# A change to a kernel

A Trainium2 kernel in raw Bass. Each change is traced through the code before it is run; then its result is given, and at the end why.

## The inputs

From the reference program:

~~~python
kernel_name = 'mk_vit_tower_d2_tok_img1024_r4_707bb9'
~~~

The reference program's inputs, by name, type and shape:

~~~text
x: float32 [16, 256, 256, 1]
L0_tok_Wa: float32 [1024, 1]
L0_tok_ba: float32 [1]
L0_tok_Wd1: float32 [3072, 3]
L0_tok_bd1: float32 [3]
L0_tok_Wd2: float32 [12288, 3]
L0_tok_bd2: float32 [3]
L0_tok_Wd3: float32 [49152, 3]
L0_tok_bd3: float32 [3]
L0_attn_Wq: float32 [256, 256]
L0_attn_bq: float32 [256]
L0_attn_Wk: float32 [256, 256]
L0_attn_bk: float32 [256]
L0_attn_Wv: float32 [256, 256]
L0_attn_bv: float32 [256]
L0_ffn_gate_w: float32 [8, 256]
L0_ffn_gate_b: float32 [8]
L0_ffn_w1: float32 [8, 256, 1024]
L0_ffn_b1: float32 [8, 1024]
L0_ffn_w3: float32 [8, 256, 1024]
L0_ffn_b3: float32 [8, 1024]
L0_ffn_w2: float32 [8, 512, 256]
L0_ffn_b2: float32 [8, 256]
L0_ffn_sw1: float32 [256, 1024]
L0_ffn_sb1: float32 [1024]
L0_ffn_sw3: float32 [256, 1024]
L0_ffn_sb3: float32 [1024]
L0_ffn_sw2: float32 [512, 256]
L0_ffn_sb2: float32 [256]
L1_attn_ln1_g: float32 [256]
L1_attn_ln1_b: float32 [256]
L1_attn_ln2_g: float32 [256]
L1_attn_ln2_b: float32 [256]
L1_attn_time_decay: float32 [256]
L1_attn_time_first: float32 [256]
L1_attn_time_mix_k: float32 [256]
L1_attn_time_mix_v: float32 [256]
L1_attn_time_mix_r: float32 [256]
L1_attn_att_Wk: float32 [256, 256]
L1_attn_att_Wv: float32 [256, 256]
L1_attn_att_Wr: float32 [256, 256]
L1_attn_att_Wo: float32 [256, 256]
L1_attn_cm_k: float32 [256]
L1_attn_cm_r: float32 [256]
L1_attn_ffn_Wk: float32 [1024, 256]
L1_attn_ffn_Wr: float32 [256, 256]
L1_attn_ffn_Wv: float32 [256, 1024]
L1_ffn_w_up: float32 [1024, 256]
L1_ffn_w_down: float32 [256, 1024]
~~~

## The kernel

This version passes the check below. Parts that the changes do not touch are left out, as marked.

~~~python
from contextlib import ExitStack
import concourse.bass as bass
from concourse import mybir
F32 = mybir.dt.float32
F32R = mybir.dt.float32r
ALU = mybir.AluOpType
ACT = mybir.ActivationFunctionType
AX = mybir.AxisListType
P = 128
B, S, D = 16, 256, 256
KT = D // P
NT = B * S // P
BT = 4
NB = NT // BT
BLK = BT * P
BI = BLK // S
TI = S // P
XS = S + 2
LN_EPS = 1e-5
E, TOPK, I = 8, 2, 512
# ... lines 21 to 26 stand in the diff
    return bass.ds(start, size)
class Chip:
    def __init__(self, nc, ctx):
        self.nc, self.ctx = nc, ctx
        self.h = ctx.enter_context(nc.sbuf_tensor("h", [P, NT, D], F32))
        self.mv = ctx.enter_context(nc.sbuf_tensor("mean_var", [P, NT, 2], F32))
        self.ident = ctx.enter_context(nc.sbuf_tensor("ident", [P, P], F32))
# ... lines 34 to 60 left out
def split_matmuls(pe, out, weights, moving, first=True, last=True):
    n = len(weights)
    for k in range(n):
# ... lines 64 to 66 left out
        mm = pe.matmul(out, w_lo, m_hi, start=False, stop=(last and k == n - 1))
# ... lines 68 to 72 left out
    def sem(name):
        taken.append(nc.alloc_semaphore(name))
        return taken[-1]
    return sem
def wavelet_stage(chip, x, wd, wa, bias, h_rows, consts):
# ... lines 78 to 81 left out
    with ExitStack() as ctx:
        def sb(name, shape, dt=F32):
            return ctx.enter_context(nc.sbuf_tensor(name, shape, dt))
        sem = stage_semaphores(nc, ctx)
# ... lines 86 to 120 left out
        with nc.Block() as block:
# ... lines 122 to 143 left out
            def _(pool):
                for q in range(NQ):
                    pool.wait_ge(s_half, q + 1)
                    out = img[:, q].rearrange("p (r two) c -> p r two c", two=2)
                    pool.tensor_tensor(out[:, :, 0], lo_out[:, q % 2], hi_out[:, q % 2], ALU.add).then_inc(s_row, 1)
                    pool.tensor_tensor(out[:, :, 1], lo_out[:, q % 2], hi_out[:, q % 2], ALU.subtract).then_inc(s_row, 1)
            @block.tensor
            def _(pe):
                pe.wait_ge(s_const, n_const)
                pe.wait_ge(s_parts, 1)
                pe.matmul(sums[:, :], group[:, :], parts[:].rearrange("p q w -> p (q w)"), start=True, stop=True).then_inc(s_sums, 1)
            @block.scalar
            def _(act):
                act.wait_ge(s_logit, 1)
                act.activation(wts[:, :, 0:9], logits[:, :, 0:9], ACT.Exp).then_inc(s_exp, 1)
                act.activation(wts[:, :, 9:10], logits[:, :, 9:10], ACT.Sigmoid).then_inc(s_exp, 1)
            @block.vector
            def _(dve):
# ... lines 162 to 272 left out
                step(dve.memset(chip.x_hi[:, :, :, 0:1].bitcast(F32), 0.0))
# ... lines 274 to 280 stand in the diff
    Q, K, V = 0, 1, 2
    ORDER = (K, V, Q)
    with ExitStack() as ctx:
        def sb(name, shape, dt=F32):
            return ctx.enter_context(nc.sbuf_tensor(name, shape, dt))
        def ps(name, shape):
            return ctx.enter_context(nc.psum_tensor(name, shape, F32))
        sem = stage_semaphores(nc, ctx)
# ... lines 289 to 291 left out
        tri = sb("tri", [P, P])
        ones = sb("ones", [P, P])
# ... lines 294 to 297 left out
        rstd = sb("rstd", [P, NT])
        eps = sb("eps", [P, 1])
        zeros = sb("zeros", [P, D])
        p_t = ps("p_t", [P, BLK])
# ... lines 302 to 312 left out
        s_xn = sem("xn_ready")
        s_tr = sem("transposed")
# ... lines 315 to 328 left out
        s_zeroed = sem("slots_zeroed")
# ... lines 330 to 341 left out
        s_y = sem("y_ready")
# ... lines 343 to 345 left out
        with nc.sbuf_tensor("w_raw", [P, 3, KT, D], F32) as w_raw, nc.sbuf_tensor("fourier", [P, KT, NF], F32) as fourier, \
                nc.sbuf_tensor("inv_raw", [P, 2, D], F32) as inv_raw, nc.sbuf_tensor("b_raw", [P, KT, 4], F32) as b_raw, \
                nc.sbuf_tensor("alt_cols", [P, P], F32) as alt_cols, nc.Block() as block:
            @block.sync
            def _(sp):
                for dst, src in ((w_raw[:], a["w_qkv"].rearrange("(w k p) d -> p w k d", w=3, p=P)),
                                 (fourier[:], a["fourier"].rearrange("(k p) f -> p k f", p=P)),
                                 (inv_raw[:], a["inverse"].rearrange("(k p) d -> p k d", p=P)),
                                 (b_raw[:], a["b_qkv"].rearrange("(k p) w -> p k w", p=P)),
                                 (alt_cols[:], a["alt_cols"]), (alt_row[:], a["alt_row"]),
                                 (tri[:], a["tri"]), (ones[:], a["ones"])):
                    sp.dma_start(dst, src).then_inc(s_ld, 16)
            @block.tensor
            def _(pe):
                pe.wait_ge(s_ld, 16 * 8)
                for n in range(3 * KT):
# ... lines 362 to 365 left out
                    for k in range(KT):
                        mm = pe.matmul(out, w_raw[:, w, k, mt * P:(mt + 1) * P], fourier[:, k], start=(k == 0), stop=(k == KT - 1))
                    mm.then_inc(s_wf, 1)
                for part in range(3):
                    for k in range(KT):
                        lhs = alt_cols[:, :] if part == 2 else fourier[:, k, part * P:(part + 1) * P]
                        mm = pe.matmul(p_n[:, 4 * part:4 * part + 4], lhs, b_raw[:, k], start=(k == 0), stop=(k == KT - 1))
                mm.then_inc(s_wf, 1)
            @block.scalar
            def _(act):
                act.wait_ge(s_var, 1)
                act.activation(rstd[:, :], rstd[:, :], ACT.Sqrt).then_inc(s_std, 1)
# ... lines 378 to 398 left out
        xn = sb("xn", [P, BT, D])
# ... lines 400 to 412 left out
        with nc.Block() as block:
# ... lines 414 to 421 stand in the diff
                    if kt == 0:
                        pe.wait_ge(s_xn, BT * (i + 1))
                    if kt or not first:
                        pe.wait_ge(s_lo, KT * i + kt)
                    for t in range(BT):
                        mm = pe.transpose(p_t[:, t * P:(t + 1) * P], xn[:, t, kt * P:(kt + 1) * P], chip.ident[:, :])
                    mm.then_inc(s_tr, 1)
                def nyquist(i, first=False):
# ... lines 430 to 432 left out
                    for t in range(BT):
                        for k in range(KT):
                            mm = pe.matmul(p_n[:, 4 * t:4 * t + 4], x_full[:, k, t * P:(t + 1) * P], w_nyq[:, k], start=(k == 0), stop=(k == KT - 1))
                    mm.then_inc(s_nq, 1)
# ... lines 437 to 687 left out
class Routing:
# ... lines 689 to 698 stand in the diff
            return ctx.enter_context(nc.sbuf_tensor(name, shape, dt))
        def ps(name, shape):
# ... lines 701 to 707 stand in the diff
        before = sb("before", [P, E, E])
        tri = sb("tri_g", [P, P])
# ... lines 710 to 715 stand in the diff
        red = sb("red", [P, NT])
# ... lines 717 to 722 left out
        slots = sb("slots", [P, E, NT])
        fits = sb("fits", [P, E, NT // BT])
        blocks = sb("blocks", [P, E])
        last = sb("last_block", [P, E])
        base = sb("first_block", [P, E])
        pick = sb("pick", [P, NT, E])
# ... lines 729 to 731 left out
        p_t = [ps(f"p_t_g{k}", [P, BLK]) for k in range(KT)]
# ... lines 733 to 738 left out
        s_xn = sem("g_xn_ready")
        s_keep = sem("g_xn_kept")
        s_xa = sem("g_later_set")
        s_tr = sem("g_transposed")
# ... lines 743 to 748 left out
        s_mx = sem("gate_max_taken")
# ... lines 750 to 764 stand in the diff
                pe.wait_ge(s_ready, 1)
                def transposes(i, first=False):
                    pe.wait_ge(s_xn, BT * (i + 1))
                    if not first:
# ... lines 769 to 775 stand in the diff
                    if not first:
                        pe.wait_ge(s_sc, i)
                    for t in range(BT):
                        for k in range(KT):
                            mm = pe.matmul(p_g[:, t], x_full[:, parity, k, t * P:(t + 1) * P], w_gate[:, k], start=(k == 0), stop=(k == KT - 1))
                    mm.then_inc(s_gt, 1)
                transposes(0, first=True)
                transposes(1)
                gates(0, 0, first=True)
                with pe.Fori(0, NB // 2 - 1, 1) as n:
                    transposes(2 * n + 2)
                    gates(2 * n + 1, 1)
                    transposes(2 * n + 3)
                    gates(2 * n + 2, 0)
                gates(NB - 1, 1)
                pe.wait_ge(s_sel, 1)
                picked = chosen[:].rearrange("p e t -> p (e t)")
                pe.matmul(p_n[:, 0], tri[:, :], picked, start=True, stop=True)
                pe.matmul(p_n[:, 1], ones[:, :], picked, start=True, stop=True).then_inc(s_cnt, 1)
            @block.scalar
            def _(act):
                act.wait_ge(s_var, 1)
                act.activation(rstd[:, :], rstd[:, :], ACT.Sqrt).then_inc(s_std, 1)
                def rows(i, parity, first=False):
                    if not first:
                        act.wait_ge(s_gt, i - 1)
                    for kt in range(KT):
                        act.wait_ge(s_tr, KT * i + kt + 1)
                        act.activation(chip.x_block(chip.x_hi, kt, i), p_t[kt][:, :].rearrange("p (b s) -> p b s", b=BI), ACT.Copy).then_inc(s_hi, 1)
                        act.activation(x_full[:, parity, kt], p_t[kt][:, :], ACT.Copy).then_inc(s_xf, 1)
# ... lines 806 to 813 left out
            def _(pool):
# ... lines 815 to 823 stand in the diff
                dve.wait_ge(s_std, 1)
                dve.reciprocal(rstd[:, :], rstd[:, :]).then_inc(s_ready, 1)
                dve.wait_ge(s_ready, 1)
# ... lines 827 to 835 stand in the diff
                        dve.wait_ge(s_xf, KT * i + kt + 1)
                        dve.tensor_tensor(chip.x_block(chip.x_lo, kt, i), p_t[kt][:, :].rearrange("p (b s) -> p b s", b=BI),
# ... lines 838 to 852 left out
                def chain(ins):
                    nonlocal n
                    n += 1
                    ins.then_inc(s_ch, 1)
                    dve.wait_ge(s_ch, n)
# ... lines 858 to 874 left out
                dve.tensor_scalar(chosen[:].rearrange("p e t -> p t e"), rank[:], TOPK - 0.5, None, ALU.is_lt).then_inc(s_sel, 1)
# ... lines 876 to 889 left out
                chain(dve.tensor_scalar(last[:, :], base[:, :], float(BLK), -1.0, ALU.mult, ALU.add))
                chain(dve.tensor_tensor(upto[:], upto[:], total[:], ALU.subtract))
                chain(dve.tensor_tensor(slots[:], upto[:], p_n[:, 0].rearrange("p (e t) -> p e t", e=E), ALU.add))
# ... lines 893 to 899 stand in the diff
                chain(dve.tensor_copy(route.slot[:], slot_f[:]))
class ExpertBuffers:
    def __init__(self, nc, ctx, tag):
        def sb(name, shape, dt=F32):
            return ctx.enter_context(nc.sbuf_tensor(name + tag, shape, dt))
        def ps(name, shape):
            return ctx.enter_context(nc.psum_tensor(name + tag, shape, F32))
# ... lines 907 to 937 left out
def pe_half(pe, u, s, n, j, hf, x, first):
    if not (first and j == 0):
        pe.wait_ge(s.st, 2 * NJ * n + 2 * j + hf - 1)
    for q, out in ((2 * hf, u.p1[hf]), (2 * hf + 1, u.p3[hf])):
        mm = split_matmuls(pe, out[:, :], [(u.w13_hi[:, j, k, q * P:(q + 1) * P], u.w13_lo[:, j, k, q * P:(q + 1) * P]) for k in range(KT)], x)
    mm.then_inc(s.ph, 1)
def pe_down(pe, u, s, n, j, first=False, splits=None):
# ... lines 945 to 949 left out
    for t in range(BT):
# ... lines 951 to 953 left out
        mm = pe.matmul(u.p_y[:, t], lo, u.w2_hi[:, j], start=False, stop=(j == NJ - 1), skip_group_check=True)
    mm.then_inc(s.w2[j], 1)
def pe_tile(pe, u, s, n, j, x, first=False, splits=None):
# ... lines 957 to 962 left out
def act_high(act, u, s, n, j, first=False):
# ... lines 964 to 967 left out
def act_tile(act, u, s, n, j, bias, first=False, second=False):
    for hf in range(2):
# ... lines 970 to 973 left out
        if hf == 0:
# ... lines 975 to 981 left out
            act.activation(u.sg[:, :], u.g[:, :], ACT.Sigmoid, scale=SWIGLU_ALPHA).then_inc(s.sg, 1)
# ... lines 983 to 985 left out
def dve_tile(dve, u, s, n, j, bias, first=False):
# ... lines 987 to 1004 left out
# ... lines 1005 to 1011 stand in the diff
        u = ExpertBuffers(nc, ctx, "_s")
        s = ExpertSems(sem, "_s")
        b13 = ctx.enter_context(nc.sbuf_tensor("b13_s", [P, 4 * NJ], F32))
        b2 = ctx.enter_context(nc.sbuf_tensor("b2_s", [P, 1, D], F32))
# ... lines 1016 to 1022 stand in the diff
            chunks.append((u.w2_hi[:].rearrange("p j d -> p (j d)"), u.w2_lo[:].rearrange("p j d -> p (j d)"), a["w2"][E * P:(E + 1) * P, :]))
            @block.sync
            def _(sp):
                sp.dma_start(b13[:, :], a["b13"][E * P:(E + 1) * P, :]).then_inc(s_ld, 16)
                sp.dma_start(b2[:, 0], a["b_out"][E * P:(E + 1) * P, :]).then_inc(s_ld, 16)
                for j, (_, _, src) in enumerate(chunks):
                    if j:
                        sp.wait_ge(s.c13, j)
                    sp.wait_ge(s_ld, 16 * (j + 2))
                    sp.dma_start(raw[:, :], src).then_inc(s_ld, 16)
            @block.scalar
            def _(act):
                for j, (hi, _, _) in enumerate(chunks):
                    act.wait_ge(s_ld, 48 + 16 * j)
                    act.activation(hi, raw[:, :], ACT.Copy).then_inc(s_hi, 1)
            @block.vector
            def _(dve):
                for j, (hi, lo, _) in enumerate(chunks):
                    dve.wait_ge(s_hi, j + 1)
                    dve.tensor_tensor(lo, raw[:, :], hi.bitcast(F32), ALU.subtract).then_inc(s.c13 if j < NJ else s.c2, 1)
# ... lines 1043 to 1053 stand in the diff
                def body(i, first=False):
                    x = [(chip.x_block(chip.x_hi, k, i), chip.x_block(chip.x_lo, k, i)) for k in range(KT)]
                    for j in range(NJ):
                        pe_tile(pe, u, s, i, j, x, first)
# ... lines 1058 to 1073 left out
            def _(dve):
# ... lines 1075 to 1083 left out
                def body(i, first=False):
                    for j in range(NJ):
                        dve_tile(dve, u, s, i, j, bias, first)
                        if j == LAG - 1 and not first:
                            results(i - 1)
                body(0, first=True)
                with dve.Fori(1, NB, 1) as i:
# ... lines 1091 to 1097 stand in the diff
            return ctx.enter_context(nc.sbuf_tensor(name, shape, dt))
        sem = stage_semaphores(nc, ctx)
        u = ExpertBuffers(nc, ctx, "_r")
        s = ExpertSems(sem, "_r")
        w13_raw = sb("w13_raw", [P, NJ, KT, 4 * P])
# ... lines 1103 to 1114 stand in the diff
        s_h13 = sem("w13_hi_ready")
        s_h2 = sem("w2_hi_ready")
# ... lines 1117 to 1133 stand in the diff
                        sp.dma_start(w13_raw[:, j], a["w13"][ds((e * NJ + j) * P, P), :].rearrange("p (k c) -> p k c", k=KT)).then_inc(s_r13[j], 16)
                def load_w2(n, first=False):
                    e = expert_of(n)
                    if not first:
                        sp.wait_ge(s.c2, n)
                        sp.wait_ge(s.st, 2 * NJ * (n - 1) + 1)
# ... lines 1140 to 1208 stand in the diff
            def _(act):
                def high13(n, j, first=False):
# ... lines 1211 to 1213 left out
                    act.activation(u.w13_hi[:, j], w13_raw[:, j], ACT.Copy).then_inc(s_h13, 1)
                def high2(n):
                    act.wait_ge(s_r2, 16 * (n + 1))
                    act.activation(u.w2_hi[:], w2_raw[:], ACT.Copy).then_inc(s_h2, 1)
                def rows(n):
# ... lines 1219 to 1230 stand in the diff
                        if not last:
                            high13(n + 1, j)
                        if j == 1 and not last:
# ... lines 1234 to 1240 left out
                with act.Fori(2, NRB - 1, 1) as n:
# ... lines 1242 to 1247 stand in the diff
                    for kt in range(KT):
                        dve.wait_ge(s_xh, KT * n + kt + 1)
                        dve.tensor_tensor(x_lo[:, kt, ds(n % 2, 1)], p_t[kt][:, :].unsqueeze(1), x_hi[:, kt, ds(n % 2, 1)].bitcast(F32),
                                          ALU.subtract).then_inc(s_xl, 1)
# ... lines 1252 to 1258 stand in the diff
                    def bias(j, q):
# ... lines 1260 to 1276 left out
                dve_low(dve, u, s, NRB - 1, NJ - 1)
                results(NRB - 1, 0)
def ring_block(part, kt, i, first=1):
# ... lines 1280 to 1290 stand in the diff
        def ps(name, shape):
            return ctx.enter_context(nc.psum_tensor(name, shape, F32))
        sem = stage_semaphores(nc, ctx)
# ... lines 1294 to 1302 left out
        rstd = sb("rstd1", [P, 2, NT])
        offset = sb("offset1", [P, NT])
        s_vec = sem("vectors_loaded")
        s_pd = sem("mix_prep_dve")
# ... lines 1307 to 1331 stand in the diff
                act.activation(decay[:, :], vecs[:, :, 5], ACT.Exp).then_inc(s_pa, 1)
                act.wait_ge(s_bs, 2)
                act.activation(rstd[:], rstd[:], ACT.Sqrt).then_inc(s_pa, 1)
            @block.vector
            def _(dve):
                h_stats.start(dve)
                dve.wait_ge(s_vec, 48)
                dve.tensor_scalar(one_m[:], vecs[:, :, 0:KV], -1.0, 1.0, ALU.mult, ALU.add).then_inc(s_pd, 1)
# ... lines 1340 to 1342 left out
                for k in range(KT):
                    for v in range(KV):
                        dve.tensor_scalar(w_f[:, k, 0, v], w_raw[:, k, v], vecs[:, k, v:v + 1], None, ALU.mult).then_inc(s_pd, 1)
                        dve.tensor_scalar(w_f[:, k, 1, v], w_raw[:, k, v], one_m[:, k, v:v + 1], None, ALU.mult).then_inc(s_pd, 1)
                n = 3 + 2 * KT * KV
                dve.wait_ge(s_pd, n)
                dve.tensor_copy(wm_hi[:].rearrange("p k m v d -> p (k m v d)"), w_f[:].rearrange("p k m v d -> p (k m v d)")).then_inc(s_pd, 1)
                dve.tensor_copy(wo_hi[:], wo_raw[:]).then_inc(s_pd, 1)
                dve.wait_ge(s_pd, n + 2)
                dve.tensor_tensor(wm_lo[:].rearrange("p k m v d -> p (k m v d)"), w_f[:].rearrange("p k m v d -> p (k m v d)"),
                                  wm_hi[:].bitcast(F32).rearrange("p k m v d -> p (k m v d)"), ALU.subtract).then_inc(s_pd, 1)
# ... lines 1354 to 1369 stand in the diff
                dve.scalar_tensor_tensor(out=rstd[:, 1], in0=rstd[:, 0], scalar=LN_EPS, in1=chip.mv[:, :, 1], op0=ALU.mult, op1=ALU.add).then_inc(s_bs, 1)
                dve.wait_ge(s_pa, 2)
                dve.reciprocal(rstd[:], rstd[:]).then_inc(s_pd, 1)
                dve.wait_ge(s_pd, n + 6)
                dve.scalar_tensor_tensor(out=offset[:, :], in0=chip.mv[:, :, 0], scalar=-1.0, in1=rstd[:, 0], op0=ALU.mult, op1=ALU.mult).then_inc(s_pd, 1)
        def pair(name, shape):
            return [sb(f"{name}{m}", shape) for m in range(KT)]
        xn = sb("xn1", [P, BT, D])
# ... lines 1378 to 1380 left out
        keep, add = pair("keep", [P, BLK]), pair("add", [P, BLK])
# ... lines 1382 to 1386 left out
        p_t = [ps(f"p_t1_{k}", [P, BLK]) for k in range(KT)]
# ... lines 1388 to 1390 left out
        s_xn = sem("xn1_ready")
        s_tr = sem("transposed1")
# ... lines 1393 to 1417 left out
        s_y = sem("wo_applied")
# ... lines 1419 to 1452 left out
                def body(i, first=False, ahead=2):
                    projections(i, (4, 5))
                    if ahead >= 2:
                        transposes(i + 2)
                    if ahead >= 1:
                        projections(i + 1, (0, 1, 2, 3))
                    outputs(i, first)
# ... lines 1460 to 1648 left out
        def sb(name, shape, dt=F32):
            return ctx.enter_context(nc.sbuf_tensor(name, shape, dt))
        def ps(name, shape):
            return ctx.enter_context(nc.psum_tensor(name, shape, F32))
        sem = stage_semaphores(nc, ctx)
# ... lines 1654 to 1661 left out
        rstd = sb("rstd2", [P, NT])
# ... lines 1663 to 1669 left out
            def _(sp):
                for dst, src in ((vecs[:], a["cm_vecs"].rearrange("(k p) v -> p k v", p=P)),
                                 (wr_raw[:], a["w_r2"].rearrange("(k p) o -> p k o", p=P)),
                                 (wk_raw[:], a["w_k2"].rearrange("(k p) o -> p k o", p=P)),
                                 (wv_raw[:], a["w_v2"].rearrange("(k p) o -> p k o", p=P))):
                    sp.dma_start(dst, src).then_inc(s_vec, 16)
            @block.scalar
            def _(act):
                act.wait_ge(s_pd, 1)
                act.activation(rstd[:, :], rstd[:, :], ACT.Sqrt).then_inc(s_pa, 1)
                act.wait_ge(s_vec, 64)
                act.activation(wk_hi[:], wk_raw[:], ACT.Copy).then_inc(s_pa, 1)
                act.activation(wv_hi[:], wv_raw[:], ACT.Copy).then_inc(s_pa, 1)
                act.activation(wr_hi[:], wr_raw[:], ACT.Copy).then_inc(s_pa, 1)
# ... lines 1684 to 1694 left out
        xn = sb("xn2", [P, BT, D])
# ... lines 1696 to 1707 left out
        p_t = [ps(f"p_t2_{k}", [P, BLK]) for k in range(KT)]
# ... lines 1709 to 1711 left out
        s_xn = sem("xn2_ready")
        s_tr = sem("transposed2")
# ... lines 1714 to 1732 left out
                def transposes(i):
                    pe.wait_ge(s_xn, BT * (i + 1))
                    for kt in range(KT):
                        for t in range(BT):
                            mm = pe.transpose(p_t[kt][:, t * P:(t + 1) * P], xn[:, t, kt * P:(kt + 1) * P], chip.ident[:, :])
                        mm.then_inc(s_tr, 1)
# ... lines 1739 to 1802 left out
                def gates(i, first):
                    if not first:
                        act.wait_ge(s_h, BT * i)
                    for n in range(2):
                        act.wait_ge(s_r, 2 * i + n + 1)
                        act.activation(gate[:, 2 * n:2 * n + 2], p_r[:, 2 * n:2 * n + 2], ACT.Sigmoid).then_inc(s_g, 1)
# ... lines 1809 to 1915 left out
    LAG = 3
    RING = 4
    with ExitStack() as ctx:
        def sb(name, shape, dt=F32):
            return ctx.enter_context(nc.sbuf_tensor(name, shape, dt))
        def ps(name, shape):
            return ctx.enter_context(nc.psum_tensor(name, shape, F32))
        sem = stage_semaphores(nc, ctx)
# ... lines 1924 to 1927 left out
        ones = sb("ones3", [P, P])
        root = sb("root", [P, 2, NT])
        scale = sb("scale3", [P, NT])
# ... lines 1931 to 1939 left out
            def _(sp):
                for dst, src in ((up_raw[:], a["w_up"].rearrange("(k p) o -> p k o", p=P)),
                                 (down_raw[:], a["w_down"].rearrange("(k p) o -> p k o", p=P)), (ones[:], a["ones"])):
                    sp.dma_start(dst, src).then_inc(s_ld, 16)
            @block.tensor
            def _(pe):
                pe.wait_ge(s_pd, 2)
                pe.matmul(total[:, :], ones[:, :], abs_sum[:, :], start=True, stop=True).then_inc(s_tot, 1)
            @block.scalar
            def _(act):
                act.wait_ge(s_pa, 1)
                act.activation(root[:], root[:], ACT.Sqrt).then_inc(s_pa, 1)
# ... lines 1952 to 1976 left out
        xn = sb("xn3", [P, BT, D])
# ... lines 1978 to 1983 left out
        p_t = ps("p_t3", [P, BLK])
# ... lines 1985 to 1987 left out
        s_xn = sem("xn3_ready")
        s_tr = sem("transposed3")
# ... lines 1990 to 2005 left out
            def _(sp):
                with sp.Fori(0, NB, 1) as i:
                    sp.wait_ge(s_h, BT * (i + 1))
                    sp.dma_start(out[ds(i * BLK, BLK), :].rearrange("(t p) c -> p t c", p=P), chip.h[:, ds(BT * i, BT)]).then_inc(s_o, 16)
                sp.wait_ge(s_o, 16 * NB)
# ... lines 2011 to 2184 left out
def build_program(nc, a, out, scratch):
    with ExitStack() as ctx:
        chip = Chip(nc, ctx)
# ... lines 2188 to 2200 stand in the diff
    import numpy as np
    f = {k: np.asarray(v) for k, v in inputs.items()}
    a = {"x": f["x"].reshape(B * S // 8, 8 * 256)}
    for name, w, rows, cols in (("wd_fine", f["L0_tok_Wd3"], 4, 128), ("wd_mid", f["L0_tok_Wd2"], 2, 64), ("wd_coarse", f["L0_tok_Wd1"], 1, 32)):
# ... lines 2205 to 2232 left out
    b1 = np.concatenate([f["L0_ffn_b1"], f["L0_ffn_sb1"][None]]).reshape(E + 1, I // P, P, 2)
    b3 = np.concatenate([f["L0_ffn_b3"], f["L0_ffn_sb3"][None]]).reshape(E + 1, I // P, P, 2)
# ... lines 2235 to 2240 stand in the diff
    zero = np.zeros(D, np.float32)
    a["mix_vecs"] = np.stack([g["time_mix_k"], g["time_mix_v"], g["time_mix_r"], g["ln1_g"], g["ln1_b"], g["time_decay"], g["time_first"], zero], axis=1)
# ... lines 2243 to 2251 left out
def kernel(**inputs):
# ... lines 2253 to 2256 left out
    nc = bacc.Bacc("TRN2", target_bir_lowering=False, num_devices=1)
# ... lines 2258 to 2265 stand in the diff
~~~

## The check

Each version is built for the chip and then run in the instruction-level simulator with its race detector on. The run must end, and the outputs must be finite and agree with the reference within bounds. A version can fail by a data race, a semaphore race, a deadlock, NaN or inf, wrong values, a read of memory that it has not written, or a refusal by the build. The simulator fills memory that was never written with NaN and refuses most reads of bytes that still belong to an earlier tile.

## Change 1, to the kernel above

~~~diff
--- before.py
+++ after.py
@@ -21,6 +21,7 @@
 NJ = I // P
 LAG = 2
 NRB = TOPK * NT // BT + E - 1
+NTOK = B * S
 SWIGLU_ALPHA, SWIGLU_LIMIT = 1.702, 7.0
 U32, I32 = mybir.dt.uint32, mybir.dt.int32
 def ds(start, size):
@@ -274,7 +275,7 @@
                 step(dve.memset(chip.x_lo[:, :, :, 0:1].bitcast(F32), 0.0))
                 stats.finish(dve)
                 settled()
-def attention_stage(chip, a, slot_x):
+def attention_stage(chip, a, scratch):
     nc = chip.nc
     EPS = 1e-8
     NF = D + 2
@@ -414,8 +415,10 @@
             @block.sync
             def _(sp):
                 sp.wait_ge(s_zero, 1)
-                sp.dma_start(slot_x.rearrange("(n p) d -> p n d", p=P), zeros[:, :].unsqueeze(1).to_broadcast([P, NRB * BT, D])).then_inc(s_zeroed, 16)
-                sp.wait_ge(s_zeroed, 16)
+                sp.dma_start(scratch["xn"][NTOK:NTOK + P, :], zeros[:, :]).then_inc(s_zeroed, 16)
+                sp.dma_start(scratch["h_acc"][NTOK:NTOK + P, :], zeros[:, :]).then_inc(s_zeroed, 16)
+                sp.dma_start(scratch["slots"], a["slot_init"]).then_inc(s_zeroed, 16)
+                sp.wait_ge(s_zeroed, 48)
             @block.tensor
             def _(pe):
                 def transposes(i, kt, first=False):
@@ -689,10 +692,11 @@
     def __init__(self, nc, ctx):
         def sb(name, shape, dt=F32):
             return ctx.enter_context(nc.sbuf_tensor(name, shape, dt))
-        self.weight = sb("choice_weight", [P, TOPK, NT])
+        self.pair = sb("choice_pair", [P, TOPK, NT, 2], U32)
+        self.token = sb("slot_token", [P, NRB * BT, 2], U32)
         self.slot = sb("choice_slot", [P, TOPK, NT], U32)
         self.expert = sb("block_expert", [1, NRB], I32)
-def gate_stage(chip, a, route, xn):
+def gate_stage(chip, a, route, xn, xn_rows):
     nc = chip.nc
     with ExitStack() as ctx:
         def sb(name, shape, dt=F32):
@@ -701,7 +705,6 @@
             return ctx.enter_context(nc.psum_tensor(name, shape, F32))
         sem = stage_semaphores(nc, ctx)
         rstd = sb("rstd_g", [P, NT])
-        xn_blk = sb("xn_g", [P, BT, D])
         x_full = sb("x_full_g", [P, 2, KT, BLK])
         w_gate = sb("w_gate", [P, KT, E])
         b_gate = sb("b_gate", [P, E])
@@ -710,6 +713,7 @@
         ones = sb("ones_g", [P, P])
         counts = sb("counts", [P, NT // BT])
         numbers = sb("numbers", [P, NRB])
+        token = sb("token", [P, NT], U32)
         later = sb("later", [P, E, NT])
         score = sb("score", [P, NT, E])
         biased = sb("biased", [P, NT, E])
@@ -750,15 +754,20 @@
         s_ex = sem("gate_exp")
         s_sel = sem("chosen_ready")
         s_cnt = sem("chosen_counted")
-        LOADS = 7
+        LOADS = 8
         with nc.Block() as block:
             @block.sync
             def _(sp):
                 for dst, src in ((w_gate[:], a["gate_w"].rearrange("(k p) e -> p k e", p=P)),
                                  (b_gate[:], a["gate_b"].partition_broadcast(P)),
                                  (before[:], a["before"].rearrange("p (e f) -> p e f", e=E)),
-                                 (tri[:], a["tri"]), (ones[:], a["ones"]), (counts[:], a["counts"]), (numbers[:], a["numbers"])):
+                                 (tri[:], a["tri"]), (ones[:], a["ones"]), (counts[:], a["counts"]), (numbers[:], a["numbers"]),
+                                 (token[:, :], a["token_ids"])):
                     sp.dma_start(dst, src).then_inc(s_ld, 16)
+                with sp.Fori(0, NB, 1) as i:
+                    sp.wait_ge(s_xn, BT * (i + 1))
+                    sp.dma_start(xn_rows[ds(i * BLK, BLK), :].rearrange("(t p) d -> p t d", p=P), xn[:, ds(BT * i, BT)]).then_inc(s_keep, 16)
+                sp.wait_ge(s_keep, 16 * NB)
             @block.tensor
             def _(pe):
                 pe.wait_ge(s_ld, 16 * LOADS)
@@ -769,7 +778,7 @@
                         pe.wait_ge(s_lo, KT * i)
                     for kt in range(KT):
                         for t in range(BT):
-                            mm = pe.transpose(p_t[kt][:, t * P:(t + 1) * P], xn_blk[:, t, kt * P:(kt + 1) * P], chip.ident[:, :])
+                            mm = pe.transpose(p_t[kt][:, t * P:(t + 1) * P], xn[:, ds(BT * i + t, 1), kt * P:(kt + 1) * P], chip.ident[:, :])
                         mm.then_inc(s_tr, 1)
                 def gates(i, parity, first=False):
                     pe.wait_ge(s_xf, KT * (i + 1))
@@ -815,9 +824,6 @@
                 pool.memset(later[:], 1.0).then_inc(s_xa, 1)
                 pool.wait_ge(s_xa, 1)
                 pool.memset(later[:, :, 0:1], 0.0).then_inc(s_xa, 1)
-                with pool.Fori(0, NB, 1) as i:
-                    pool.wait_ge(s_xn, BT * (i + 1))
-                    pool.tensor_copy(xn[:, ds(BT * i, BT)], xn_blk[:]).then_inc(s_keep, 1)
             @block.vector
             def _(dve):
                 dve.tensor_scalar(rstd[:, :], chip.mv[:, :, 1], LN_EPS, None, ALU.add).then_inc(s_var, 1)
@@ -827,9 +833,8 @@
                 def rows(i, first=False):
                     if not first:
                         dve.wait_ge(s_tr, KT * i)
-                        dve.wait_ge(s_keep, i)
-                    for t in range(BT):
-                        dve.tensor_scalar(xn_blk[:, t:t + 1], chip.h[:, ds(BT * i + t, 1)], chip.mv[:, ds(BT * i + t, 1), 0], rstd[:, ds(BT * i + t, 1)],
+                    for t in range(BT):
+                        dve.tensor_scalar(xn[:, ds(BT * i + t, 1)], chip.h[:, ds(BT * i + t, 1)], chip.mv[:, ds(BT * i + t, 1), 0], rstd[:, ds(BT * i + t, 1)],
                                           ALU.subtract, ALU.mult).then_inc(s_xn, 1)
                 def rows_low(i):
                     for kt in range(KT):
@@ -893,7 +898,8 @@
                 chain(dve.tensor_tensor(slots[:], slots[:], last[:, :].unsqueeze(2).to_broadcast([P, E, NT]), ALU.add))
                 for c in range(TOPK):
                     chain(dve.scalar_tensor_tensor(out=pick[:], in0=rank[:], scalar=float(c), in1=score[:], op0=ALU.is_equal, op1=ALU.mult))
-                    chain(dve.tensor_reduce(route.weight[:, c], pick[:], AX.X, ALU.add))
+                    chain(dve.tensor_reduce(route.pair[:, c, :, 1].bitcast(F32), pick[:], AX.X, ALU.add))
+                    chain(dve.tensor_copy(route.pair[:, c, :, 0], token[:, :]))
                     chain(dve.scalar_tensor_tensor(out=pick[:], in0=rank[:], scalar=float(c), in1=slots[:].rearrange("p e t -> p t e"),
                                                    op0=ALU.is_equal, op1=ALU.mult))
                     chain(dve.tensor_reduce(slot_f[:, c], pick[:], AX.X, ALU.add))
@@ -1005,7 +1011,7 @@
     dve.wait_ge(s.gl, k + 1)
     dve.wait_ge(s.sg, k + 1)
     dve.tensor_tensor(u.hid[:, j % 2], u.gl[:, :], u.sg[:, :], ALU.mult).then_inc(s.hm, 1)
-def shared_expert_stage(chip, a, route, xn, slot_x):
+def shared_expert_stage(chip, a, route, scratch):
     nc = chip.nc
     with ExitStack() as ctx:
         sem = stage_semaphores(nc, ctx)
@@ -1016,7 +1022,9 @@
         s_b2 = sem("shared_bias_added")
         s_ld = sem("shared_loaded")
         s_hi = sem("shared_hi_ready")
-        s_sent = sem("rows_sent")
+        s_sent = sem("slots_listed")
+        s_tab = sem("slot_list_loaded")
+        s_h0 = sem("shared_sum_stored")
         with nc.sbuf_tensor("raw_s", [P, KT * 4 * P], F32) as raw, nc.Block() as block:
             chunks = [(u.w13_hi[:, j].rearrange("p k c -> p (k c)"), u.w13_lo[:, j].rearrange("p k c -> p (k c)"),
                        a["w13"][(E * NJ + j) * P:(E * NJ + j + 1) * P, :]) for j in range(NJ)]
@@ -1043,11 +1051,20 @@
         def bias(j, q):
             return b13[:, 4 * j + q:4 * j + q + 1]
         with nc.Block() as block:
+            @block.sync
+            def _(sp):
+                sp.wait_ge(s_sent, 16 * TOPK * NT)
+                sp.dma_start(route.token[:], scratch["slots"].rearrange("(n p) v -> p n v", p=P)).then_inc(s_tab, 16)
+                with sp.Fori(0, NB, 1) as i:
+                    sp.wait_ge(s.out, BT * (i + 1))
+                    sp.dma_start(scratch["h_acc"][ds(i * BLK, BLK), :].rearrange("(t p) d -> p t d", p=P), chip.h[:, ds(BT * i, BT)]).then_inc(s_h0, 16)
+                sp.wait_ge(s_tab, 16)
+                sp.wait_ge(s_h0, 16 * NB)
             @block.gpsimd
             def _(pool):
                 for t in range(NT):
                     for c in range(TOPK):
-                        pool.indirect_dma_start(slot_x, bass.IndirectOffsetOnAxis(ap=route.slot[:, c, t:t + 1], axis=0), xn[:, t], None).then_inc(s_sent, 16)
+                        pool.indirect_dma_start(scratch["slots"], bass.IndirectOffsetOnAxis(ap=route.slot[:, c, t:t + 1], axis=0), route.pair[:, c, t], None).then_inc(s_sent, 16)
                 pool.wait_ge(s_sent, 16 * TOPK * NT)
             @block.tensor
             def _(pe):
@@ -1091,7 +1108,7 @@
                     body(i)
                 dve_low(dve, u, s, NB - 1, NJ - 1)
                 results(NB - 1)
-def routed_experts_stage(chip, a, route, slot_x, slot_y):
+def routed_experts_stage(chip, a, route, scratch):
     nc = chip.nc
     with ExitStack() as ctx:
         def sb(name, shape, dt=F32):
@@ -1103,12 +1120,14 @@
         w2_raw = sb("w2_raw", [P, NJ, D])
         b13 = sb("b13", [P, 2, 4 * NJ])
         b2 = sb("b2", [P, 2, D])
-        x_in = sb("x_in", [P, BT, D])
+        x_in = sb("x_in", [P, 2, BT, D])
         x_hi = sb("xs_hi", [P, KT, 2, BLK], F32R)
         x_lo = sb("xs_lo", [P, KT, 2, BLK], F32R)
         y_out = sb("y_out", [P, 2, BT, D])
         p_t = [ctx.enter_context(nc.psum_tensor(f"p_t_r{k}", [P, BLK], F32)) for k in range(KT)]
-        s_x = sem("slot_rows_loaded")
+        weight = route.token[:].bitcast(F32)
+        s_x = [sem(f"slot_rows_gathered{r}") for r in range(2)]
+        s_ys = sem("y_weighted")
         s_b = sem("slot_biases_loaded")
         s_r13 = [sem(f"w13_loaded{j}") for j in range(NJ)]
         s_r2 = sem("w2_loaded")
@@ -1117,17 +1136,14 @@
         s_tr = sem("slots_transposed")
         s_xh = sem("slots_hi_ready")
         s_xl = sem("slots_lo_ready")
-        s_y = [sem(f"y_stored{r}") for r in range(2)]
+        s_y = sem("y_added")
         with nc.Block() as block:
             @block.sync
             def _(sp):
                 def expert_of(n):
                     return sp.value_load(route.expert[0:1, ds(n, 1)], min_val=0, max_val=E - 1)
-                def load_rows(n, first=False):
+                def load_w13(n, first=False):
                     e = expert_of(n)
-                    if not first:
-                        sp.wait_ge(s_tr, KT * n)
-                    sp.dma_start(x_in[:], slot_x[ds(n * BLK, BLK), :].rearrange("(t p) d -> p t d", p=P)).then_inc(s_x, 16)
                     for j in range(NJ):
                         if not first:
                             sp.wait_ge(s.c13, NJ * (n - 1) + j + 1)
@@ -1140,69 +1156,79 @@
                     sp.dma_start(w2_raw[:], a["w2"][ds(e * P, P), :].rearrange("p (j d) -> p j d", j=NJ)).then_inc(s_r2, 16)
                     sp.dma_start(b13[:, ds(n % 2, 1)], a["b13"][ds(e * P, P), :].unsqueeze(1)).then_inc(s_b, 16)
                     sp.dma_start(b2[:, ds(n % 2, 1)], a["b_out"][ds(e * P, P), :].unsqueeze(1)).then_inc(s_b, 16)
-                def store(n, parity):
-                    sp.wait_ge(s.out, BT * (n + 1))
-                    sp.dma_start(slot_y[ds(n * BLK, BLK), :].rearrange("(t p) d -> p t d", p=P), y_out[:, parity]).then_inc(s_y[parity], 16)
-                load_rows(0, first=True)
+                load_w13(0, first=True)
                 load_w2(0, first=True)
-                load_rows(1)
+                load_w13(1)
                 load_w2(1)
-                with sp.Fori(0, (NRB - 3) // 2, 1) as m:
-                    for parity in range(2):
-                        load_rows(2 * m + 2 + parity)
-                        store(2 * m + parity, parity)
-                        load_w2(2 * m + 2 + parity)
-                load_rows(NRB - 1)
-                store(NRB - 3, 0)
-                load_w2(NRB - 1)
-                store(NRB - 2, 1)
-                store(NRB - 1, 0)
-                for parity in range(2):
-                    sp.wait_ge(s_y[parity], 16 * ((NRB + 1 - parity) // 2))
+                with sp.Fori(2, NRB, 1) as n:
+                    load_w13(n)
+                    load_w2(n)
             @block.gpsimd
             def _(pool):
+                def gather(n):
+                    if n >= 2:
+                        pool.wait_ge(s_tr, KT * (n - 1))
+                    for t in range(BT):
+                        pool.indirect_dma_start(x_in[:, n % 2, t], None, scratch["xn"],
+                                                bass.IndirectOffsetOnAxis(ap=route.token[:, BT * n + t, 0:1], axis=0)).then_inc(s_x[n % 2], 16)
+                def add_rows(n):
+                    pool.wait_ge(s_ys, BT * (n + 1))
+                    for t in range(BT):
+                        if n or t:
+                            pool.wait_ge(s_y, 16 * (BT * n + t))
+                        pool.indirect_dma_start(scratch["h_acc"], bass.IndirectOffsetOnAxis(ap=route.token[:, BT * n + t, 0:1], axis=0),
+                                                y_out[:, n % 2, t], None, compute_op=ALU.add).then_inc(s_y, 16)
                 def split13(n, j):
                     pool.wait_ge(s_h13, NJ * n + j + 1)
                     pool.tensor_tensor(u.w13_lo[:, j], w13_raw[:, j], u.w13_hi[:, j].bitcast(F32), ALU.subtract).then_inc(s.c13, 1)
                 def split2(n):
                     pool.wait_ge(s_h2, n + 1)
                     pool.tensor_tensor(u.w2_lo[:], w2_raw[:], u.w2_hi[:].bitcast(F32), ALU.subtract).then_inc(s.c2, 1)
+                gather(0)
+                gather(1)
                 for j in range(NJ):
                     split13(0, j)
                 split2(0)
                 for j in range(NJ):
                     split13(1, j)
-                with pool.Fori(1, NRB - 1, 1) as n:
+                for n in range(1, NRB):
                     for j in range(NJ):
                         if j == LAG - 1:
                             split2(n)
-                        split13(n + 1, j)
-                split2(NRB - 1)
+                            if n + 1 < NRB:
+                                gather(n + 1)
+                        if n + 1 < NRB:
+                            split13(n + 1, j)
+                    add_rows(n - 1)
+                add_rows(NRB - 1)
+                pool.wait_ge(s_y, 16 * BT * NRB)
             @block.tensor
             def _(pe):
                 def x(n):
                     return [(x_hi[:, k, ds(n % 2, 1)], x_lo[:, k, ds(n % 2, 1)]) for k in range(KT)]
-                def transposes(n, first=False):
-                    pe.wait_ge(s_x, 16 * (n + 1))
+                def transposes(n, parity, first=False):
+                    pe.wait_ge(s_x[parity], 8 * BT * (n - parity + 2))
                     if not first:
                         pe.wait_ge(s_xl, KT * n)
                     for kt in range(KT):
                         for t in range(BT):
-                            mm = pe.transpose(p_t[kt][:, t * P:(t + 1) * P], x_in[:, t, kt * P:(kt + 1) * P], chip.ident[:, :])
+                            mm = pe.transpose(p_t[kt][:, t * P:(t + 1) * P], x_in[:, parity, t, kt * P:(kt + 1) * P], chip.ident[:, :])
                         mm.then_inc(s_tr, 1)
-                def body(n, first=False, last=False):
+                def body(n, parity, first=False, last=False):
                     x = [(x_hi[:, k, ds(n % 2, 1)], x_lo[:, k, ds(n % 2, 1)]) for k in range(KT)]
                     pe.wait_ge(s_xl, KT * (n + 1))
                     for j in range(NJ):
                         pe.wait_ge(s.c13, NJ * n + j + 1)
                         pe_tile(pe, u, s, n, j, x, first, n + 1)
                         if j == 1 and not last:
-                            transposes(n + 1)
-                transposes(0, first=True)
-                body(0, first=True)
-                with pe.Fori(1, NRB - 1, 1) as n:
-                    body(n)
-                body(NRB - 1, last=True)
+                            transposes(n + 1, 1 - parity)
+                transposes(0, 0, first=True)
+                body(0, 0, first=True)
+                with pe.Fori(0, (NRB - 3) // 2, 1) as m:
+                    body(2 * m + 1, 1)
+                    body(2 * m + 2, 0)
+                body(NRB - 2, 1)
+                body(NRB - 1, 0, last=True)
                 for j in range(NJ - LAG, NJ):
                     pe_down(pe, u, s, NRB - 1, j)
             @block.scalar
@@ -1219,12 +1245,19 @@
                     for kt in range(KT):
                         act.wait_ge(s_tr, KT * n + kt + 1)
                         act.activation(x_hi[:, kt, ds(n % 2, 1)], p_t[kt][:, :].unsqueeze(1), ACT.Copy).then_inc(s_xh, 1)
+                def weighted(n):
+                    for t in range(BT):
+                        tile = y_out[:, ds(n % 2, 1), t]
+                        act.wait_ge(s.out, BT * n + t + 1)
+                        act.activation(tile, tile, ACT.Copy, scale=weight[:, ds(BT * n + t, 1), 1]).then_inc(s_ys, 1)
                 def body(n, first=False, second=False, last=False):
                     def bias(j, q):
                         return b13[:, ds(n % 2, 1), 4 * j + q]
                     act.wait_ge(s_b, 32 * (n + 1))
                     for j in range(NJ):
                         act_tile(act, u, s, n, j, bias, first, second)
+                        if j == LAG and not first:
+                            weighted(n - 1)
                         if j == LAG - 1 and not first:
                             act.wait_ge(s.w2[NJ - 1], n)
                             high2(n)
@@ -1242,6 +1275,7 @@
                     body(n)
                 body(NRB - 1, last=True)
                 act_high(act, u, s, NRB - 1, NJ - 1)
+                weighted(NRB - 1)
             @block.vector
             def _(dve):
                 def rows(n):
@@ -1252,7 +1286,7 @@
                 def results(n, parity):
                     dve.wait_ge(s.w2[NJ - 1], n + 1)
                     if not isinstance(n, int) or n > 1:
-                        dve.wait_ge(s_y[parity], 8 * (n - parity))
+                        dve.wait_ge(s_y, 16 * BT * (n - 1))
                     for t in range(BT):
                         dve.tensor_tensor(y_out[:, parity, t:t + 1], u.p_y[:, t:t + 1], b2[:, ds(n % 2, 1)], ALU.add).then_inc(s.out, 1)
                 def body(n, parity, first=False, last=False):
@@ -1280,11 +1314,10 @@
     return part[:, kt, ds(BI * (i % 2), BI), first:first + S]
 def by_image(tile):
     return tile.rearrange("p (b s) -> p b s", b=BI)
-def time_mix_stage(chip, a, route, slot_y, x1, mv1):
+def time_mix_stage(chip, a, h_acc, x1, mv1):
     nc = chip.nc
     KV = 3
     NO_STATE = -1e38
-    RING = 8
     with ExitStack() as ctx:
         def sb(name, shape, dt=F32):
             return ctx.enter_context(nc.sbuf_tensor(name, shape, dt))
@@ -1307,25 +1340,18 @@
         s_pa = sem("mix_prep_act")
         s_bs = sem("variance_ready1")
         x1_stats = TileStats("x1_stats", sb, sem)
-        s_got = [sem(f"rows_gathered{n}") for n in range(RING)]
-        s_add = sem("rows_added")
+        s_got = [sem(f"h_loaded{i}") for i in range(NB)]
         h_stats = TileStats("h_stats", sb, sem)
         with nc.sbuf_tensor("wm_raw", [P, KT, KV, D], F32) as w_raw, nc.sbuf_tensor("wo_raw", [P, KT, D], F32) as wo_raw, \
-                nc.sbuf_tensor("wm_f", [P, KT, 2, KV, D], F32) as w_f, nc.sbuf_tensor("expert_rows", [P, RING, TOPK, D], F32) as rows, \
-                nc.Block() as block:
+                nc.sbuf_tensor("wm_f", [P, KT, 2, KV, D], F32) as w_f, nc.Block() as block:
             @block.sync
             def _(sp):
                 for dst, src in ((vecs[:], a["mix_vecs"].rearrange("(k p) v -> p k v", p=P)),
                                  (w_raw[:], a["w_kvr"].rearrange("(k p) (v o) -> p k v o", p=P, v=KV)),
                                  (wo_raw[:], a["w_o"].rearrange("(k p) o -> p k o", p=P))):
                     sp.dma_start(dst, src).then_inc(s_vec, 16)
-            @block.gpsimd
-            def _(pool):
-                for t in range(NT):
-                    if t >= RING:
-                        pool.wait_ge(s_add, TOPK * (t - RING + 1))
-                    for c in range(TOPK):
-                        pool.indirect_dma_start(rows[:, t % RING, c], None, slot_y, bass.IndirectOffsetOnAxis(ap=route.slot[:, c, t:t + 1], axis=0)).then_inc(s_got[t % RING], 16)
+                for i in range(NB):
+                    sp.dma_start(chip.h[:, BT * i:BT * (i + 1)], h_acc[i * BLK:(i + 1) * BLK, :].rearrange("(t p) d -> p t d", p=P)).then_inc(s_got[i], 16)
             @block.scalar
             def _(act):
                 act.wait_ge(s_vec, 48)
@@ -1354,16 +1380,9 @@
                 dve.tensor_tensor(wo_lo[:], wo_raw[:], wo_hi[:].bitcast(F32), ALU.subtract).then_inc(s_pd, 1)
                 dve.wait_ge(s_pa, 1)
                 dve.tensor_scalar(decay[:, :], decay[:, :], -1.0, None, ALU.mult).then_inc(s_pd, 1)
-                for t in range(NT):
-                    dve.wait_ge(s_got[t % RING], 16 * TOPK * (t // RING + 1))
-                    for c in range(TOPK):
-                        if c:
-                            dve.wait_ge(s_add, TOPK * t + c)
-                        dve.scalar_tensor_tensor(out=chip.h[:, t], in0=rows[:, t % RING, c], scalar=route.weight[:, c, t:t + 1], in1=chip.h[:, t],
-                                                 op0=ALU.mult, op1=ALU.add).then_inc(s_add, 1)
-                    if t % BT == BT - 1:
-                        dve.wait_ge(s_add, TOPK * (t + 1))
-                        h_stats.block(dve, chip.h, chip.mv, t // BT)
+                for i in range(NB):
+                    dve.wait_ge(s_got[i], 16)
+                    h_stats.block(dve, chip.h, chip.mv, i)
                 h_stats.finish(dve)
                 dve.tensor_scalar(rstd[:, 0], chip.mv[:, :, 1], LN_EPS, None, ALU.add).then_inc(s_bs, 1)
                 dve.wait_ge(s_bs, 1)
@@ -2188,13 +2207,13 @@
         route = Routing(nc, ctx)
         with nc.sbuf_tensor("x_hi", [P, KT, B, XS], F32R) as chip.x_hi, nc.sbuf_tensor("x_lo", [P, KT, B, XS], F32R) as chip.x_lo:
             wavelet_stage(chip, a["x"], [a["wd_fine"], a["wd_mid"], a["wd_coarse"]], a["wa"], a["wave_bias"], scratch["h_rows"], a)
-            attention_stage(chip, a, scratch["slot_x"])
+            attention_stage(chip, a, scratch)
             with nc.sbuf_tensor("xn_rows", [P, NT, D], F32) as xn:
-                gate_stage(chip, a, route, xn)
-                shared_expert_stage(chip, a, route, xn, scratch["slot_x"])
-        routed_experts_stage(chip, a, route, scratch["slot_x"], scratch["slot_y"])
+                gate_stage(chip, a, route, xn, scratch["xn"])
+            shared_expert_stage(chip, a, route, scratch)
+        routed_experts_stage(chip, a, route, scratch)
         with nc.sbuf_tensor("x1", [P, NT, D], F32) as x1, nc.sbuf_tensor("mv1", [P, NT, 2], F32) as mv1:
-            time_mix_stage(chip, a, route, scratch["slot_y"], x1, mv1)
+            time_mix_stage(chip, a, scratch["h_acc"], x1, mv1)
             channel_mix_stage(chip, a, x1, mv1)
         ternary_stage(chip, a, out)
 def layout(inputs):
@@ -2235,6 +2254,10 @@
     a["b13"] = np.stack([b1, b3], axis=-1).transpose(0, 2, 1, 3, 4).reshape((E + 1) * P, -1)
     a["counts"] = np.broadcast_to(np.arange(NT // BT, dtype=np.float32) * BLK, (P, NT // BT))
     a["numbers"] = np.broadcast_to(np.arange(NRB, dtype=np.float32), (P, NRB))
+    p = np.arange(P, dtype=np.uint32)
+    a["token_ids"] = (np.arange(NT, dtype=np.uint32)[None, :] * P + p[:, None]).astype(np.uint32)
+    spare = np.tile(NTOK + p, NRB * BT).astype(np.uint32)
+    a["slot_init"] = np.stack([spare, np.zeros_like(spare)], axis=1)
     w2 = np.concatenate([f["L0_ffn_w2"], f["L0_ffn_sw2"][None]]).reshape(E + 1, I // P, P, D)
     a["w2"] = w2.transpose(0, 2, 1, 3).reshape((E + 1) * P, -1)
     g = {k[8:]: v for k, v in f.items() if k.startswith("L1_attn_")}
@@ -2258,8 +2281,9 @@
     args = {k: nc.dram_tensor(f"in_{k}", v.shape, mybir.dt.from_np(v.dtype), kind="ExternalInput").ap() for k, v in arrays.items()}
     out = nc.dram_tensor("out_h", (B * S, D), F32, kind="ExternalOutput").ap()
     scratch = {"h_rows": nc.dram_tensor("h_rows", (B * S, D), F32, kind="Internal").ap(),
-               "slot_x": nc.dram_tensor("slot_x", (NRB * BLK, D), F32, kind="Internal").ap(),
-               "slot_y": nc.dram_tensor("slot_y", (NRB * BLK, D), F32, kind="Internal").ap()}
+               "xn": nc.dram_tensor("token_rows", (NTOK + P, D), F32, kind="Internal").ap(),
+               "h_acc": nc.dram_tensor("h_acc", (NTOK + P, D), F32, kind="Internal").ap(),
+               "slots": nc.dram_tensor("slot_list", (NRB * BLK, 2), U32, kind="Internal").ap()}
     build_program(nc, args, out, scratch)
     r = run_bass_kernel_spmd(nc, [{f"in_{k}": v for k, v in arrays.items()}], core_ids=[0])
     return r.results[0]["out_h"].reshape(B, S, D)
~~~

### Trace

1. Hunks in order.
- `NTOK` = 4096 is added. Attention replaces the `slot_x` zero fill with three DMAs: spare rows of `xn`, spare rows of `h_acc`, and `slot_init` into `slots`, waited at 48.
- Routing: `weight` becomes `pair` [P,2,32,2] U32, and `token` [P,92,2] is added.
- Gate: `xn_blk` goes; `xn` is written directly and stored by sync on `s_keep`; Pool's copy and DVE's wait on `s_keep` go; LOADS is 8; `pair` is filled.
- Shared: (token, weight) pairs are scattered to `slots`, loaded back into `route.token`, and `chip.h` is stored to `h_acc`.
- Routed: Pool gathers into `x_in` [P,2,BT,D] and accumulates `y_out` into `h_acc`. ACT scales by the weight. Sync loses the row loads and all `store` calls.
- Time mix: the gather goes and `chip.h` is reloaded per block. `build_program`, `layout` and the DRAM tensors follow.

2. Constants: NT=32, NB=8, NJ=4, LAG=2, KT=2, BT=4, NRB = 2·32/4+7 = 23.

3. Does anything read unwritten DRAM? `slots` has 11776 rows, all filled from `slot_init`. Spare indices 4096..4223 hit rows NTOK..NTOK+127, and both tensors have those rows zeroed by `zeros[:, :]` under the wait at 48. Rows 0..4095 of `xn` are stored in the gate stage and waited at `16 * NB`; those of `h_acc` are stored in the shared stage and waited too. Closed.

4. Can one accumulating DMA name a row twice? The Trainium skill's DMA page says duplicate indices lose addends. One DMA covers 128 slots of one expert block. A token appears once per expert, and a spare row is 4096+p for its own partition p. No duplicates. Between DMAs, `pool.wait_ge(s_y, 16 * (BT * n + t))` serialises the read-modify-writes.

5. Gate: `xn` is written once per block, so the removed `s_keep` wait guarded only the vanished `xn_blk`. PE waits `s_xn` ≥ 4(i+1) and sync waits the same. The `pair` reduce is fp32 through a bitcast, and the token copy holds values under 4096, exact in fp32. Both are chained. LOADS=8 matches eight sources.

6. Shared: the list load waits `s_sent` ≥ 16·64, the full total of all scatters. `h_acc` block i is sent after `s.out` ≥ 4(i+1). `xn` is freed before this stage, where it has no reader left. Time mix: each `s_got[i]` carries one DMA and its wait is 16. Sound.

7. Gather slots. Block n writes `x_in[:, n % 2]` after `s_tr` ≥ 2(n-1), so the transposes of n-2 are complete. PE waits `8*BT*(n-parity+2)`: n=0 gives 64, n=1 gives 64, n=2 gives 128, n=22 gives 768. Each block adds 64 on its parity's semaphore. Match. The PE loop m=0..9 covers bodies 1..20, then 21 and 22.

8. `y_out` slots. results(n) waits `s_y` ≥ 64(n-1), so add_rows(n-2) has landed. weighted(n) waits `s.out` per tile, and add_rows waits `s_ys` ≥ 4(n+1). The slot is ordered in every direction.

9. Is there a cycle? Pool at n: split13(n+1,0), split2(n), gather(n+1), splits 1..3, add_rows(n-1). split2(n) needs high2(n), which ACT issues at j=1 after `s.w2[3]` ≥ n; PE meets that inside tile (n,1), before `transposes(n + 1, ...)`. add_rows(n-1) needs weighted(n-1) at ACT j=2, which needs results(n-1); those need add_rows(n-3), issued at the end of iteration n-2. No cycle in the printed lines.

10. Which waits went with sync's `store`? Before, each trip ran `load_rows(n)`, `store(n-2)`, `load_w2(n)`. `store(n-2)` held `sp.wait_ge(s.out, BT * (n - 1))`, so results(n-2) was complete before `load_w2(n)` issued. Now `load_w13(n)` is followed directly by `load_w2(n)`. What does `load_w2(n)` overwrite? `w2_raw`, `b13[n % 2]` and `b2[n % 2]`. The last is read by `results(n-2)` through `b2[:, ds(n % 2, 1)]`.

11. Do the remaining waits cover that read? Take n=2. results(0) reads `b2[:, 0]` on DVE and increments `s.out` to 4. Sync waits:
- `s.c13` ≥ 5..8: split13(1, 0..3), which depend on ACT copies only.
- `s.c2` ≥ 2: split2(1), after high2(1), after `s.w2[3]` ≥ 1. That says PE has finished the down product of block 0, the same event results(0) waits for. It does not say that DVE has read `b2`.
- `s.st` ≥ 9: the first half of tile (1,0), as `pe_half`'s arithmetic shows; results(0) comes later, since it needs the down product in PE's tile (1,1).

12. Could a hidden path order it? Pool before split2(1) has only splits and gathers. ACT's `weighted(0)`, which waits `s.out`, runs at j=2 of body 1, after high2(1) at j=1. The second `add_rows` does not help either: before split2(n-1), Pool has issued add_rows(n-3), whose `s_ys` shows results(n-3), one block short. The routed DVE lines that place `results` are left out; the shared stage puts it after the tile at j=1, and no printed wait of ACT or PE before high2 needs its increment.

13. For a middle trip, n=10: sync needs c2 ≥ 10 and st ≥ 73; results(8) reads b2 slot 0 during body 9. The last, n=22, has the same gap against results(20). The DMA into `b2` and the DVE read fork from the same PE event and never rejoin. high2, split2 and DMA latency make the read likely to finish first in time, so values would probably be right, but no semaphore states the order.

14. Weighing: the data paths, counts, index uniqueness and initialisation hold up. The fault is the `b2` reuse, an unordered DRAM-to-SBUF write against a VectorE read, first at n=2. It exists on every schedule as a missing order, so the race detector is expected to report it. Residual doubt lies in the left-out DVE placement. Forecast: data race.

Verdict before the run: it fails with a data race (chance of passing: 24 in 100).

### Result

The version was refused by the build.

~~~text
AssertionError: a register-held lhsT / LDWEIGHTS address is not supported with float32 operands
  line 2212, in build_program: gate_stage(chip, a, route, xn, scratch["xn"])
  line 771, in gate_stage: @block.tensor
  line 795, in _: transposes(2 * n + 2)
  line 781, in transposes: mm = pe.transpose(p_t[kt][:, t * P:(t + 1) * P], xn[:, ds(BT * i + t, 1), kt * P:(kt + 1) * P], chip.ident[:, :])
~~~

## Trying a fix

The build refuses `transposes(2 * n + 2)`: its `pe.transpose` loads float32 `xn` as the stationary operand at `ds(BT * i + t, 1)`, and inside `pe.Fori` `i` comes from a register. The change replaced `xn_blk[:, t, ...]`, whose address was fixed. `transposes(0, first=True)` and `transposes(1)` pass, their `i` being integers. A repair has to give every stationary address at build time: a Python `range` in place of PE's three-trip loop keeps the direct use of `xn`, where a block copy would bring back `xn_blk`. The routed transposes already use a Python `parity`. The refusal also hid steps 10 to 13's `b2` reuse: `load_w2(n)` needs `s.out` at `BT * (n - 1)`, the wait lost with `store`, so sync gets it back.

~~~diff
--- before.py
+++ after.py
@@ -779,5 +779,5 @@
                     for kt in range(KT):
                         for t in range(BT):
-                            mm = pe.transpose(p_t[kt][:, t * P:(t + 1) * P], xn[:, ds(BT * i + t, 1), kt * P:(kt + 1) * P], chip.ident[:, :])
+                            mm = pe.transpose(p_t[kt][:, t * P:(t + 1) * P], xn[:, BT * i + t, kt * P:(kt + 1) * P], chip.ident[:, :])
                         mm.then_inc(s_tr, 1)
                 def gates(i, parity, first=False):
@@ -792,5 +792,5 @@
                 transposes(1)
                 gates(0, 0, first=True)
-                with pe.Fori(0, NB // 2 - 1, 1) as n:
+                for n in range(NB // 2 - 1):
                     transposes(2 * n + 2)
                     gates(2 * n + 1, 1)
@@ -1163,4 +1163,5 @@
                 with sp.Fori(2, NRB, 1) as n:
                     load_w13(n)
+                    sp.wait_ge(s.out, BT * (n - 1))
                     load_w2(n)
             @block.gpsimd
~~~

With `n` a Python integer, all eight blocks name fixed columns of `xn`, and the waits keep their counts. The added `s.out` wait puts `results(n - 2)` before the overwrite of `b2[n % 2]`; that result needs only `add_rows(n - 4)` and earlier weights, so no cycle appears. The remaining risk is later code that the build had not yet reached: the bitcast `pair` output, the register-held `scale`, the indirect accumulation. A pass is more likely than not. Chance of passing: 66 in 100.

The patched version was refused by the build.

~~~text
AssertionError: semaphore name "h_loaded0" already allocated
  line 2288, in kernel: build_program(nc, args, out, scratch)
  line 2217, in build_program: time_mix_stage(chip, a, scratch["h_acc"], x1, mv1)
  line 1344, in time_mix_stage: s_got = [sem(f"h_loaded{i}") for i in range(NB)]
  line 75, in sem: taken.append(nc.alloc_semaphore(name))
~~~

### A second try, on top of the first

The run shows the first fault gone: `gate_stage`, the shared stage and the routed stage are now traced, and the build stops later, in `time_mix_stage`. It has not yet tested the restored `s.out` wait. The new message says that `sem(f"h_loaded{i}")` at `i` = 0 asks `nc.alloc_semaphore` for the name "h_loaded0", which is already allocated. The change set this off when it replaced `rows_gathered{n}` by `h_loaded{i}`. The list itself uses each index from 0 to 7 once, so the earlier holder is likely a left-out line that uses the same name. A repair has to supply eight names that are free. Renaming at this printed place is enough, since every wait and increment goes through `s_got`. Other semaphore names added by the change already passed.

~~~diff
--- before.py
+++ after.py
@@ -1342,5 +1342,5 @@
         s_bs = sem("variance_ready1")
         x1_stats = TileStats("x1_stats", sb, sem)
-        s_got = [sem(f"h_loaded{i}") for i in range(NB)]
+        s_got = [sem(f"mix_h_acc_loaded{i}") for i in range(NB)]
         h_stats = TileStats("h_stats", sb, sem)
         with nc.sbuf_tensor("wm_raw", [P, KT, KV, D], F32) as w_raw, nc.sbuf_tensor("wo_raw", [P, KT, D], F32) as wo_raw, \
~~~

The new prefix matches no printed name, so the eight semaphores can be allocated, and their number equals the eight of the former ring. Each still carries one DMA of 16 and one wait at 16. Behind this refusal stand the unchanged later stages, lowering and the simulator, where the register-held `scale`, the accumulation into `h_acc` and the restored `s.out` wait are tested for the first time. A pass is likely, with that doubt left. Chance of passing: 71 in 100.

The patched version passed the check.

The run confirms that the patched version passes the check, though it was not run on a chip. Fixed addresses and free semaphore names cure the two refusals. No run tested the restored `s.out` wait alone. It stands before all of `load_w2`, so it also holds back `w2_raw` and `b13`, while the trace found only `b2` to need it; the lines that read `b13` are left out. PE's rolled gate loop is given up. The earlier holder of the name was a guess at left-out lines.

## Why change 1 failed

The Trainium skill's page "TensorE: Matmul & The Clock Gate" gives a transpose as `out = in.T @ identity` and a matmul as `lhsT.T @ rhs`, so the transposed data is lhsT. The build allows no register-held address there for float32. Before the change, `xn_blk[:, t, ...]` depended on Python integers alone. The second refusal rests on another rule: a semaphore name that is already allocated cannot be allocated again.

On a chip. The build refuses this version, so no program exists and nothing reaches a chip.

The trace in hindsight. Step 5 left the gap. What it says holds, but it checked the gate stage only for waits, the freed `xn_blk`, the `pair` reduce, the token copy and LOADS. It never took up the changed `pe.transpose(...)` line as an operand, and step 1 does not list it either. That a float32 stationary operand of PE may move with the loop register was assumed silently. No step looked at the new semaphore names of the time mix.

The printed code hinted at the operand rule. `gates` takes `parity` as a Python integer for its stationary `x_full[:, parity, k, ...]`, and the routed stage pairs its PE loop so that `x_in[:, parity, t, ...]` stays static. In that PE block `ds(n % 2, 1)` appears only in `x_hi` and `x_lo`, passed as the moving side.

Step 14 is the false step: it let the gate's data path pass, and its forecast ranked a run-time race above build checks that come before any run. The `b2` gap of steps 10 to 13 recounts correctly from the printed lines, though those that place `results` in the routed DVE loop are left out, and no run showed it: both refusals came first, and the patched version already has the wait.

To carry over. When a change makes a float32 matmul's stationary operand, or the data of a float32 transpose, follow a `Fori` variable or another register value, check whether its address is still an integer at build time.
